# A change to a kernel

A Trainium2 kernel in raw Bass. Each change is traced through the code before it is run; then its result is given, and at the end why.

## The inputs

From the reference program:

~~~python
kernel_name = 'mk_vit_tower_cls_d1_tok_img768_r4_0b9cc5'
~~~

The reference program's inputs, by name, type and shape:

~~~text
x: float32 [16, 3, 96, 96]
cls_tok: float32 [1, 1, 192]
L0_tok_ln_gamma: float32 [3840]
L0_tok_ln_beta: float32 [3840]
L0_tok_W: float32 [192, 3840]
L0_tok_b: float32 [192]
L0_attn_wq: float32 [192, 192]
L0_attn_wk: float32 [192, 192]
L0_attn_wv: float32 [192, 192]
L0_attn_wo: float32 [192, 192]
L0_ffn_Wg: float32 [8, 192]
L0_ffn_bg: float32 [8]
L0_ffn_Wqkv: float32 [576, 192]
L0_ffn_bqkv: float32 [576]
L0_ffn_Wproj: float32 [192, 192]
L0_ffn_bproj: float32 [192]
L0_ffn_A: float32 [8, 16, 192]
L0_ffn_ba: float32 [8, 16]
L0_ffn_Bm: float32 [8, 576, 16]
L0_ffn_bb: float32 [8, 576]
~~~

## The kernel

This version passes the check below.

~~~python
from contextlib import ExitStack
import concourse.bass as bass
from concourse import mybir
from concourse.alu_op_type import AluOpType as ALU
F32 = mybir.dt.float32
F32R = mybir.dt.float32r
BF16 = mybir.dt.bfloat16
U32 = mybir.dt.uint32
ACT = mybir.ActivationFunctionType
AX_X = mybir.AxisListType.X
P = 128
IMG = 16
CH = 3
GRID = 6
ROWS = 2 * GRID
WINS = GRID + 1
NPATCH = GRID * GRID
SEQ = NPATCH + 1
DIM = 192
HEADS = 12
HD = DIM // HEADS
EXP = 8
RANK = 16
TILES = IMG // 2
SLOT = 64
PDIM = 16 * 16 * 5 * CH
LN_EPS = 1e-5
LIN = DIM + EXP + 1
KB = DIM - P + EXP + 1
HALF = IMG // 2 * NPATCH
PAIR = 4 * HD
SMAX_SCALE = HD ** -0.5
C_ID = 0
C_SELW = C_ID + P
C_SELB = C_SELW + P
C_STACK = C_SELB + P
C_COS = C_STACK + 64
C_SIN = C_COS + HD
C_TOK = C_SIN + HD
C_NTOK = C_TOK + 1
C_ONE = C_NTOK + 1
C_W0 = C_ONE + 1
C_W1 = C_W0 + 1
C_SELS = C_W1 + 1
C_IOTA = C_SELS + 2
C_HALF = C_IOTA + EXP
C_MEAN = C_HALF + TILES
C_MASK = C_MEAN + 1
C_N = C_MASK + 6 * SEQ
L_QKV1 = 0
L_O1 = L_QKV1 + 2 * 3 * DIM
L_QKV2 = L_O1 + 2 * DIM
L_AR = L_QKV2 + 3 * 3 * DIM
L_P2 = L_AR + 2 * (P + EXP)
L_BAR = L_P2 + 2 * DIM
L_BP = L_BAR + P + EXP
L_N = L_BP + DIM
def vit_tower(nc, x, tokw, tokgb, lnb, cls, lw, con, out):
    with ExitStack() as ctx:
        def sb(name, shape, dt=F32):
            return ctx.enter_context(nc.sbuf_tensor(name, shape, dt))
        def sem(name):
            return ctx.enter_context(nc.semaphore(name))
        xin = sb("xin", [P, CH, IMG * ROWS * WINS])
        xh = sb("xh", [P, CH, IMG * ROWS * WINS], F32R)
        xl = sb("xl", [P, CH, IMG * ROWS * WINS], F32R)
        xsum = sb("xsum", [P, IMG * ROWS * WINS])
        xsq = sb("xsq", [P, 2, IMG * ROWS * WINS])
        win = sb("win", [P, CH, 10, DIM])
        wg = sb("wg", [P, 2, 10, DIM])
        ws = sb("ws", [P, CH, 8, 3 * P], F32R)
        gb = sb("gb", [P, CH * 10, 2])
        brow = sb("brow", [1, DIM + P])
        clsT = sb("clsT", [P, 2])
        cn = sb("cn", [P, C_N])
        mk = sb("mk", [P, P + 6 * SEQ], BF16)
        lws = sb("lws", [P, L_N])
        eT = sb("eT", [P, 2, TILES, P])
        rows = sb("rows", [P, DIM])
        wmean = sb("wmean", [P, DIM])
        stT = sb("stT", [P, TILES, P])
        bmrep = sb("bmrep", [P, DIM])
        st = sb("st", [P, 8, TILES])
        hid = sb("hid", [P, TILES, DIM])
        hbase = sb("hbase", [P, 2, DIM])
        bns = sb("bns", [P, 2, 6])
        mv = sb("mv", [P, 2, 4])
        xn = sb("xn", [P, 2, LIN + 7])
        xT = sb("xT", [P, 2, P])
        xwT = sb("xwT", [P, P])
        hwT = sb("hwT", [P, P])
        hal = sb("hal", [P, P + EXP])
        rt = sb("rt", [P, 8, EXP])
        rti = sb("rti", [P, EXP], U32)
        hw = sb("hw", [P, P])
        rc = win[:, 0, 0:2].rearrange("p a (g d) -> p (a g) d", d=HD)
        rs = win[:, 0, 2:4].rearrange("p a (g d) -> p (a g) d", d=HD)
        qr = sb("qr", [P, 2, 24, 32])
        vs = sb("vs", [P, 2, HEADS, 32])
        qT = sb("qT", [P, 2, 3, P])
        kT = sb("kT", [P, 2, 3, P])
        pr = sb("pr", [P, 6, 2, SLOT])
        mx = sb("mx", [P, HEADS])
        pT = sb("pT", [P, 6, 2, SLOT])
        rec = sb("rec", [P, 2, HEADS])
        oT = sb("oT", [P, 2, P])
        pso = ctx.enter_context(nc.psum_tensor("pso", [P, 2, 512], F32))
        ppt = ctx.enter_context(nc.psum_tensor("ppt", [P, 2, 512], F32))
        bank = [pso[:, 0, :], pso[:, 1, :], ppt[:, 0, :], ppt[:, 1, :]]
        bank += [ctx.enter_context(nc.psum_tensor(f"bank{i}", [P, 512], F32)) for i in range(4, 8)]
        ident = cn[:, C_ID:C_ID + P]
        identb = mk[:, 0:P]
        maskb = mk[:, P:P + 6 * SEQ]
        d_x = [sem(f"d_x{c}") for c in range(CH)]
        d_w = [sem(f"d_w{c}") for c in range(CH)]
        d_gb, d_cn, d_misc, d_lw, d_out = sem("d_gb"), sem("d_cn"), sem("d_misc"), sem("d_lw"), sem("d_out")
        v_fill = sem("v_fill")
        v_wg = sem("v_wg")
        v_xl = sem("v_xl")
        v_wl = sem("v_wl")
        v_rows = sem("v_rows")
        v_rep = sem("v_rep")
        v_var = sem("v_var")
        v_eT = sem("v_eT")
        v_rep2 = sem("v_rep2")
        v_self = sem("v_self")
        v_mv = sem("v_mv")
        v_xn = sem("v_xn")
        v_rope = sem("v_rope")
        g_qr = sem("g_qr")
        g_bias = sem("g_bias")
        a_kt = sem("a_kt")
        a_qr = sem("a_qr")
        v_p = sem("v_p")
        v_pn = sem("v_pn")
        v_h = sem("v_h")
        v_lg = sem("v_lg")
        v_hw = sem("v_hw")
        a_xh = sem("a_xh")
        a_wh = sem("a_wh")
        a_sq = sem("a_sq")
        a_eT = sem("a_eT")
        a_stT = sem("a_stT")
        a_xt = sem("a_xt")
        a_v = sem("a_v")
        a_qt = sem("a_qt")
        a_e = sem("a_e")
        a_pt = sem("a_pt")
        a_ot = sem("a_ot")
        a_re = sem("a_re")
        a_hw = sem("a_hw")
        g_fill = sem("g_fill")
        g_sum = sem("g_sum")
        g_rstd0 = sem("g_rstd0")
        g_rstd = sem("g_rstd")
        p_emb = sem("p_emb")
        p_rows = sem("p_rows")
        p_st = sem("p_st")
        p_sp = sem("p_sp")
        p_rep = sem("p_rep")
        p_ht = sem("p_ht")
        p_xt = sem("p_xt")
        p_qk = sem("p_qk")
        p_v = sem("p_v")
        p_qt = sem("p_qt")
        p_kt = sem("p_kt")
        p_s = sem("p_s")
        p_pt = sem("p_pt")
        p_o = sem("p_o")
        p_pr = sem("p_pr")
        p_ar = sem("p_ar")
        p_hw = sem("p_hw")
        block = ctx.enter_context(nc.Block())
        UNITS = 2 * TILES
        def gv(c):
            return gb[:, 10 * c:10 * c + 10, 0:1].to_broadcast([P, 10, DIM])
        @block.sync
        def _(sp):
            sp.dma_start(gb[:], tokgb).then_inc(d_gb, 16)
            for c in range(CH):
                sp.dma_start(win[:, c], tokw[:, c]).then_inc(d_w[c], 16)
            sp.dma_start(lws[:], lw).then_inc(d_lw, 16)
            for t in range(TILES):
                sp.wait_ge(v_h, TILES + t + 1)
                sp.dma_start(out[t], hid[:, t, :]).then_inc(d_out, 16)
            sp.wait_ge(d_out, 16 * TILES)
        @block.gpsimd
        def _(pool):
            nc.gpsimd.memset(qr[:], 0.0).then_inc(g_fill, 1)
            nc.gpsimd.memset(pr[:], 0.0).then_inc(g_fill, 1)
            nc.gpsimd.memset(pT[:], 0.0).then_inc(g_fill, 1)
            nc.gpsimd.memset(vs[:], 0.0).then_inc(g_fill, 1)
            nc.gpsimd.memset(xn[:], 1.0).then_inc(g_fill, 1)
            pool.wait_ge(d_cn, 16)
            nc.gpsimd.tensor_copy(mk[:, 0:P], cn[:, C_ID:C_ID + P])
            nc.gpsimd.tensor_copy(mk[:, P:P + 6 * SEQ], cn[:, C_MASK:C_N]).then_inc(g_fill, 1)
            pool.wait_ge(d_x[0], 16)
            pool.wait_ge(d_x[1], 16)
            nc.gpsimd.tensor_tensor(xsum[:], xin[:, 0], xin[:, 1], ALU.add).then_inc(g_sum, 1)
            pool.wait_ge(a_sq, 2)
            nc.gpsimd.tensor_tensor(xsq[:, 1], xsq[:, 0], xsq[:, 1], ALU.add).then_inc(g_sum, 1)
            pool.wait_ge(d_x[2], 16)
            pool.wait_ge(g_sum, 1)
            nc.gpsimd.tensor_tensor(xsum[:], xsum[:], xin[:, 2], ALU.add).then_inc(g_sum, 1)
            pool.wait_ge(a_sq, 3)
            pool.wait_ge(g_sum, 2)
            nc.gpsimd.tensor_tensor(xsq[:, 1], xsq[:, 1], xsq[:, 0], ALU.add).then_inc(g_sum, 1)
            pool.wait_ge(v_var, 1)
            nc.gpsimd.tensor_tensor(st[:, 3, :], st[:, 2, :], cn[:, C_HALF:C_HALF + TILES], ALU.pow).then_inc(g_rstd0, 1)
            def root(u):
                pool.wait_ge(v_mv, u + 1)
                if u >= 2:
                    pool.wait_ge(v_xn, u - 1)
                nc.gpsimd.tensor_tensor(mv[:, u % 2, 3:4], mv[:, u % 2, 2:3], cn[:, C_HALF:C_HALF + 1],
                                        ALU.pow).then_inc(g_rstd, 1)
            def rotate(u):
                h = HD // 2
                pool.wait_ge(v_rope, u + 1)
                if u >= 2:
                    pool.wait_ge(p_kt, u - 1)
                nc.gpsimd.tensor_tensor(qr[:, u % 2, :, 0:h], rc[:, :, 0:h], rs[:, :, h:HD], ALU.subtract)
                nc.gpsimd.tensor_tensor(qr[:, u % 2, :, h:HD], rc[:, :, h:HD], rs[:, :, 0:h], ALU.add).then_inc(g_qr, 1)
            def add_bias(u):
                pool.wait_ge(v_xn, u + 1)
                pool.wait_ge(d_lw, 16)
                nc.gpsimd.tensor_tensor(hid[:, u % TILES, :], hid[:, u % TILES, :], lws[:, L_BP:L_BP + DIM],
                                        ALU.add).then_inc(g_bias, 1)
            for u in range(UNITS):
                if u < TILES:
                    root(u)
                if u + 1 >= TILES and u + 1 < UNITS:
                    root(u + 1)
                    add_bias(u + 1)
                if u < TILES:
                    rotate(u)
        @block.scalar
        def _(act):
            for c in range(CH):
                act.dma_start(xin[:, c], x[:, c]).then_inc(d_x[c], 16)
                if c == 0:
                    act.dma_start(cn[:], con).then_inc(d_cn, 16)
            act.dma_start(brow[:], lnb).then_inc(d_misc, 16)
            act.dma_start(clsT[:], cls).then_inc(d_misc, 16)
            for c in range(CH):
                act.wait_ge(d_x[c], 16)
                nc.scalar.activation(xh[:, c], xin[:, c], ACT.Copy).then_inc(a_xh, 1)
                act.wait_ge(v_wg, c + 1)
                nc.scalar.activation(ws[:, c, :, 0:P], wg[:, c % 2, 0:8, 0:P], ACT.Copy)
                nc.scalar.activation(ws[:, c, :, 2 * P:2 * P + 64], wg[:, c % 2, 0:8, P:DIM], ACT.Copy).then_inc(a_wh, 1)
                if c == 2:
                    act.wait_ge(g_sum, 2)
                nc.scalar.activation(xsq[:, c % 2], xin[:, c], ACT.Square).then_inc(a_sq, 1)
            act.wait_ge(v_fill, 3)
            act.wait_ge(p_st, 1)
            for i in range(2):
                nc.scalar.activation(
                    stT[:, 4 * i:4 * i + 4, :].rearrange("p t (s q) -> p t s q", s=2)[:, :, :, 0:NPATCH],
                    bank[5 + i][:, 0:HALF].rearrange("p (t s q) -> p t s q", t=4, s=2), ACT.Copy).then_inc(a_stT, 1)
            act.wait_ge(p_emb, 1)
            for i in range(2):
                nc.scalar.activation(
                    eT[:, 0, 4 * i:4 * i + 4, :].rearrange("p t (s q) -> p t s q", s=2)[:, :, :, 0:NPATCH],
                    bank[i][:, 0:HALF].rearrange("p (t s q) -> p t s q", t=4, s=2), ACT.Copy).then_inc(a_eT, 1)
            def xt_evac(u):
                act.wait_ge(p_xt, u + 1)
                if u >= 1:
                    act.wait_ge(p_v, u)
                nc.scalar.activation(xT[0:64, 1, :], bank[4][0:64, 3 * P:4 * P], ACT.Copy)
                nc.scalar.activation(xT[:, 0, :], bank[4][:, 2 * P:3 * P], ACT.Copy).then_inc(a_xt, 1)
            def router_exp(u):
                act.wait_ge(v_lg, u - TILES + 1)
                nc.scalar.activation(rt[:, 2, :], rt[:, 1, :], ACT.Exp, accum_out=rt[:, 3, 0:1]).then_inc(a_re, 1)
            def hw_evac(u):
                act.wait_ge(p_hw, u - TILES + 1)
                nc.scalar.activation(xwT[0:KB, :], bank[5][0:KB, P:2 * P], ACT.Copy)
                nc.scalar.activation(hwT[:], bank[5][:, 0:P], ACT.Copy).then_inc(a_hw, 1)
            def qr_evac(u):
                act.wait_ge(p_qk, u + 1)
                act.wait_ge(p_kt, u - 1)
                nc.scalar.activation(qr[:, u % 2, :, 0:HD], bank[6][:, 0:2 * DIM].rearrange("p (g d) -> p g d", d=HD),
                                     ACT.Copy).then_inc(a_qr, 1)
            def v_evac(u):
                act.wait_ge(g_fill, 4)
                act.wait_ge(p_v, u + 1)
                if u >= 2:
                    act.wait_ge(p_o, u - 1)
                v = vs[:, u % 2].rearrange("p (n s) d -> p n (s d)", s=2)
                for s in range(2):
                    at = s * (32 + HD)
                    e = nc.scalar.activation(v[:, :, at:at + HD], bank[7][:, 0:DIM].rearrange(
                        "p (n s d) -> p n s d", s=2, d=HD)[:, :, s, :], ACT.Copy)
                e.then_inc(a_v, 1)
            def qkt_evac(u):
                act.wait_ge(p_qt, u + 1)
                if u >= 2:
                    act.wait_ge(p_s, u - 1)
                nc.scalar.activation(qT[:, u % 2].rearrange("p b t -> p (b t)"), bank[5][:, 0:3 * P],
                                     ACT.Copy).then_inc(a_qt, 1)
                act.wait_ge(p_kt, u + 1)
                nc.scalar.activation(kT[:, u % 2].rearrange("p b t -> p (b t)"), bank[6][:, 0:3 * P],
                                     ACT.Copy).then_inc(a_kt, 1)
            def exps(u):
                act.wait_ge(v_p, u + 1)
                nc.scalar.activation(pr[:, :, :, 0:SEQ], pr[:, :, :, 0:SEQ], ACT.Exp, scale=SMAX_SCALE).then_inc(a_e, 1)
            def pt_evac(u):
                act.wait_ge(g_fill, 3)
                act.wait_ge(p_pt, u + 1)
                if u >= 1:
                    act.wait_ge(p_o, u)
                nc.scalar.activation(pT[:].rearrange("p (y b) s q -> p y (b s) q", y=2)[:, :, :, 0:SEQ],
                                     ppt[:, :, 0:3 * P].rearrange("p y (g q) -> p y g q", q=SLOT)[:, :, :, 0:SEQ],
                                     ACT.Copy).then_inc(a_pt, 1)
            def o_evac(u):
                act.wait_ge(p_o, u + 1)
                if u >= 1:
                    act.wait_ge(p_pr, u)
                for k, n in ((0, P), (1, 64)):
                    e = nc.scalar.activation(oT[0:n, k, :].rearrange("p (i q) -> p i q", i=2),
                                             ppt[0:n, :, SLOT * k:SLOT * k + SLOT], ACT.Copy)
                e.then_inc(a_ot, 1)
            for u in range(UNITS + 2):
                a, b = u - 1, u - 2
                if TILES <= u < UNITS:
                    xt_evac(u)
                if 0 <= a < UNITS:
                    qkt_evac(a)
                if b >= 0:
                    pt_evac(b)
                if u < TILES:
                    xt_evac(u)
                if TILES <= u < UNITS:
                    router_exp(u)
                if 0 <= a < UNITS:
                    exps(a)
                if b >= 0:
                    o_evac(b)
                if TILES <= u < UNITS:
                    hw_evac(u)
                    qr_evac(u)
                if u < UNITS:
                    v_evac(u)
        @block.vector
        def _(dve):
            made = [0]
            def mark(ins):
                ins.then_inc(v_self, 1)
                made[0] += 1
                return made[0]
            def after(n):
                dve.wait_ge(v_self, n)
            nc.vector.memset(bank[4][:, 0:DIM], 0.0).then_inc(v_fill, 1)
            nc.vector.memset(bank[5][:, 0:HALF], 0.0)
            nc.vector.memset(bank[6][:, 0:HALF], 0.0).then_inc(v_fill, 1)
            z = mark(nc.vector.memset(stT[:], 0.0))
            nc.vector.memset(eT[:], 0.0).then_inc(v_fill, 1)
            dve.wait_ge(d_gb, 16)
            for c in range(CH):
                dve.wait_ge(d_w[c], 16)
                m = mark(nc.vector.tensor_tensor(wg[:, c % 2], win[:, c], gv(c), ALU.mult))
                after(m)
                for half in range(2):
                    lo, hi = (64, 128) if half == 0 else (0, 64)
                    ctr = wg[lo:hi, c % 2, half:4:2, :]
                    n = mark(nc.vector.tensor_tensor(ctr, ctr, wg[lo:hi, c % 2, 8:10, :], ALU.add))
                after(n)
                nc.vector.tensor_copy(rt[:, 0, 0:1], wg[:, c % 2, 0, 0:1]).then_inc(v_wg, 1)
                dve.wait_ge(a_xh, c + 1)
                nc.vector.tensor_tensor(xl[:, c], xin[:, c], xh[:, c].bitcast(F32), ALU.subtract).then_inc(v_xl, 1)
                dve.wait_ge(a_wh, c + 1)
                nc.vector.tensor_tensor(ws[:, c, :, P:2 * P], wg[:, c % 2, 0:8, 0:P],
                                        ws[:, c, :, 0:P].bitcast(F32), ALU.subtract)
                nc.vector.tensor_tensor(ws[:, c, :, 2 * P + 64:3 * P], wg[:, c % 2, 0:8, P:DIM],
                                        ws[:, c, :, 2 * P:2 * P + 64].bitcast(F32), ALU.subtract).then_inc(v_wl, 1)
            dve.wait_ge(p_rows, 1)
            nc.vector.tensor_copy(rows[:], bank[4][:, 0:DIM]).then_inc(v_rows, 1)
            dve.wait_ge(p_rep, 1)
            nc.vector.tensor_scalar(wmean[:], bank[4][:, 0:DIM], cn[:, C_MEAN:C_MEAN + 1], None, ALU.mult)
            m_rep = mark(nc.vector.tensor_copy(bmrep[:], bank[4][:, DIM:2 * DIM]))
            dve.wait_ge(d_misc, 32)
            after(z)
            cl = eT[:].rearrange("p c t (s q) -> p c t s q", s=2)
            for k in range(2):
                nc.vector.tensor_copy(cl[:, k, :, :, NPATCH],
                                      clsT[:, k:k + 1].unsqueeze(2).to_broadcast([P, TILES, 2]))
            dve.wait_ge(p_emb, 1)
            for i in range(2):
                nc.vector.tensor_copy(cl[:, 1, 4 * i:4 * i + 4, :, 0:NPATCH],
                                      bank[2 + i][:, 0:HALF].rearrange("p (t s q) -> p t s q", t=4, s=2)).then_inc(v_eT, 1)
            dve.wait_ge(p_sp, 1)
            dve.wait_ge(d_cn, 16)
            sp_ = bank[6][:, 0:2 * TILES].rearrange("p (t k) -> p k t", k=2)
            m = mark(nc.vector.tensor_copy(st[:, 0:2, :], sp_))
            after(m)
            m = mark(nc.vector.tensor_tensor(st[:, 4, :], st[:, 0, :], st[:, 0, :], ALU.mult))
            after(m)
            m = mark(nc.vector.tensor_tensor(st[:, 5, :], st[:, 1, :], st[:, 4, :], ALU.subtract))
            after(m)
            nc.vector.tensor_scalar(st[:, 2, :], st[:, 5, :], 0.0, LN_EPS, ALU.max, ALU.add).then_inc(v_var, 1)
            dve.wait_ge(g_rstd0, 1)
            m = mark(nc.vector.tensor_scalar(st[:, 6, :], st[:, 3, :], cn[:, C_TOK:C_TOK + 1],
                                             cn[:, C_NTOK:C_NTOK + 1], ALU.mult, ALU.add))
            after(m)
            after(m_rep)
            def token(u):
                dve.wait_ge(p_ht, u + 1)
                m = mark(nc.vector.scalar_tensor_tensor(hid[:, u, :], bank[5][:, 0:DIM], st[:, 6, u:u + 1],
                                                        bmrep[:], ALU.mult, ALU.add))
                after(m)
            def stats(u):
                if u >= TILES:
                    dve.wait_ge(v_h, u - TILES + 1)
                m = mark(nc.vector.bn_stats(bns[:, u % 2, :], hid[:, u % TILES, :]))
                after(m)
                m = mark(nc.vector.bn_aggr(mv[:, u % 2, 0:2], bns[:, u % 2, :]))
                after(m)
                nc.vector.tensor_scalar(mv[:, u % 2, 2:3], mv[:, u % 2, 1:2], LN_EPS, None, ALU.add).then_inc(v_mv, 1)
            def normalise(u):
                if u == 0:
                    dve.wait_ge(g_fill, 5)
                dve.wait_ge(g_rstd, u + 1)
                if u >= 2:
                    dve.wait_ge(p_xt, u - 1)
                if u >= TILES + 2:
                    dve.wait_ge(p_hw, u - TILES - 1)
                nc.vector.tensor_scalar(xn[:, u % 2, 0:DIM], hid[:, u % TILES, :], mv[:, u % 2, 0:1],
                                        mv[:, u % 2, 3:4], ALU.subtract, ALU.mult).then_inc(v_xn, 1)
            def rope(u):
                if u == 0:
                    dve.wait_ge(g_fill, 1)
                else:
                    dve.wait_ge(g_qr, u)
                dve.wait_ge(p_qk, u + 1)
                src = bank[6][:, 0:2 * DIM].rearrange("p (g d) -> p g d", d=HD)
                cos = cn[:, C_COS:C_COS + HD].unsqueeze(1).to_broadcast([P, 24, HD])
                sin = cn[:, C_SIN:C_SIN + HD].unsqueeze(1).to_broadcast([P, 24, HD])
                nc.vector.tensor_tensor(rc, src, cos, ALU.mult)
                nc.vector.tensor_tensor(rs, src, sin, ALU.mult).then_inc(v_rope, 1)
            def softmax_shift(u):
                dve.wait_ge(g_fill, 2)
                dve.wait_ge(p_s, u + 1)
                if u >= 1:
                    dve.wait_ge(p_pt, u)
                s = pso[:, :, 0:6 * SEQ].rearrange("p y (g k) -> p y g k", k=SEQ)
                m = mark(nc.vector.tensor_reduce(mx[:].rearrange("p (y g) -> p y g", y=2), s, AX_X, ALU.max))
                after(m)
                nc.vector.tensor_tensor(
                    pr[:].rearrange("p (y b) i k -> p y (b i) k", y=2)[:, :, :, 0:SEQ], s,
                    mx[:].rearrange("p (y g) -> p y g", y=2).unsqueeze(3).to_broadcast([P, 2, 6, SEQ]),
                    ALU.subtract).then_inc(v_p, 1)
            def divide(u):
                dve.wait_ge(a_e, u + 1)
                e = pr[:, :, :, 0:SEQ].rearrange("p g i k -> p (g i) k")
                m = mark(nc.vector.tensor_reduce(rec[:, 0, :], e, AX_X, ALU.add))
                after(m)
                m = mark(nc.vector.reciprocal(rec[:, 1, :], rec[:, 0, :]))
                after(m)
                nc.vector.tensor_tensor(e, e, rec[:, 1, :].unsqueeze(2).to_broadcast([P, HEADS, SEQ]),
                                        ALU.mult).then_inc(v_pn, 1)
            def residual(u):
                t = u % TILES
                dve.wait_ge(p_pr, u + 1)
                if u >= TILES:
                    dve.wait_ge(g_bias, u - TILES + 1)
                nc.vector.tensor_tensor(hid[:, t, :], hid[:, t, :], bank[4][:, 0:DIM],
                                        ALU.add).then_inc(v_h, 1)
            def router(u):
                n = u - TILES
                b = u % 2
                lg = hal[:, P:P + EXP]
                iota = cn[:, C_IOTA:C_IOTA + EXP]
                dve.wait_ge(p_ar, n + 1)
                dve.wait_ge(d_lw, 16)
                m = mark(nc.vector.tensor_tensor(hal[:], bank[4][:, 0:P + EXP], lws[:, L_BAR:L_BAR + P + EXP], ALU.add))
                after(m)
                m = mark(nc.vector.max(rt[:, 0, :], lg))
                after(m)
                nc.vector.tensor_scalar(rt[:, 1, :], lg, rt[:, 0, 0:1], None, ALU.subtract).then_inc(v_lg, 1)
                m = mark(nc.vector.max_index(rti[:], rt[:, 0, :], lg))
                after(m)
                m = mark(nc.vector.tensor_copy(rt[:, 5, 0:2], rti[:, 0:2]))
                after(m)
                nc.vector.tensor_scalar(rt[:, 6, :], iota, rt[:, 5, 0:1], 2.0, ALU.is_equal, ALU.mult)
                m = mark(nc.vector.tensor_scalar(rt[:, 7, :], iota, rt[:, 5, 1:2], 2.0, ALU.is_equal, ALU.mult))
                dve.wait_ge(a_re, n + 1)
                mr = mark(nc.vector.reciprocal(rt[:, 3, 1:2], rt[:, 3, 0:1]))
                after(m)
                m = mark(nc.vector.tensor_tensor(rt[:, 4, :], rt[:, 6, :], rt[:, 7, :], ALU.add))
                after(m)
                m = mark(nc.vector.scalar_tensor_tensor(xn[:, b, DIM:DIM + EXP], rt[:, 2, :], rt[:, 3, 1:2], rt[:, 4, :],
                                                        ALU.mult, ALU.mult))
                after(m)
                nc.vector.tensor_tensor(hw[:].rearrange("p (e r) -> p e r", r=RANK),
                                        hal[:, 0:P].rearrange("p (e r) -> p e r", r=RANK),
                                        xn[:, b, DIM:DIM + EXP].unsqueeze(2).to_broadcast([P, EXP, RANK]),
                                        ALU.mult).then_inc(v_hw, 1)
            for u in range(UNITS + 2):
                a, b = u - 1, u - 2
                if u < TILES:
                    token(u)
                    stats(u)
                    normalise(u)
                if TILES <= u < UNITS:
                    if u + 1 < UNITS:
                        stats(u + 1)
                    router(u)
                    if u + 1 < UNITS:
                        normalise(u + 1)
                if 0 <= a < UNITS:
                    softmax_shift(a)
                if u < TILES:
                    rope(u)
                if 0 <= a < UNITS:
                    divide(a)
                if b >= 0:
                    residual(b)
                if u == TILES - 1:
                    stats(TILES)
                    normalise(TILES)
        @block.tensor
        def _(pe):
            xhv = xh[:].rearrange("p c (i r m) -> p c i r m", r=ROWS, m=WINS)
            xlv = xl[:].rearrange("p c (i r m) -> p c i r m", r=ROWS, m=WINS)
            def cells(a):
                i0, i1 = (1, GRID) if a == 0 else (0, GRID - 1) if a == 3 else (0, GRID)
                r0 = 2 * i0 - 1 + a
                return i0, i1, slice(r0, r0 + 2 * (i1 - i0) - 1, 2)
            def moving(v, a, half, ih):
                return v[:, 8 * ih:8 * ih + 8, cells(a)[2], half:half + GRID]
            def patches(b, a):
                i0, i1, _ = cells(a)
                return b[:, 0:HALF].rearrange("p (n i j) -> p n i j", i=GRID, j=GRID)[:, :, i0:i1, :]
            pe.wait_ge(v_fill, 1)
            pe.wait_ge(d_gb, 16)
            def row_sums(c):
                for k in range(10):
                    n = 10 * c + k
                    g = n % 4
                    mm = pe.matmul(bank[4][32 * g:32 * g + 2, 0:DIM], gb[:, n, :], win[:, c, k, :],
                                   start=(n < 4), stop=(n >= CH * 10 - 4), tile_position=(0, 32 * g))
                return mm
            for c in range(CH):
                pe.wait_ge(d_w[c], 16)
                mm = row_sums(c)
                if c == CH - 1:
                    mm.then_inc(p_rows, 1)
                pe.wait_ge(v_xl, c + 1)
                pe.wait_ge(v_wl, c + 1)
                order = [*range(8)] if c < CH - 1 else [4, 5, 6, 7, 0, 1, 2, 3]
                for k in order:
                    kind, a2, half = k // 4, (k // 2) % 2, k % 2
                    a = 1 + a2 if kind == 0 else 3 * a2
                    first, last = c == 0 and k == 0, c == CH - 1 and k == order[-1]
                    for part, v, b0 in ((0, xhv, 0), (0, xlv, 0), (1, xhv, 0), (2, xhv, 2), (2, xlv, 2)):
                        for ih in range(2):
                            opens = first and v is xhv and part != 1
                            closes = last and ((part == 1) or (part == 2 and v is xlv))
                            mm = pe.matmul(patches(bank[b0 + ih], a), ws[:, c, k, part * P:(part + 1) * P],
                                           moving(v[:, c], a, half, ih), start=opens, stop=closes)
            mm.then_inc(p_emb, 1)
            pe.wait_ge(v_fill, 2)
            pe.wait_ge(d_cn, 16)
            pe.wait_ge(g_sum, 4)
            planes = [v.rearrange("p (i r m) -> p i r m", r=ROWS, m=WINS) for v in (xsum[:], xsq[:, 1])]
            for n, a in enumerate((1, 0, 3, 2)):
                for ih in range(2):
                    for g in range(4):
                        half = g % 2
                        w = C_ONE if a in (0, 3) else C_W0 + half
                        mm = pe.matmul(patches(bank[5 + ih][32 * g:32 * g + 1, :], a), cn[:, w:w + 1],
                                       moving(planes[g // 2], a, half, ih), start=(n == 0), stop=(n == 3),
                                       tile_position=(0, 32 * g))
            mm.then_inc(p_st, 1)
            pe.wait_ge(v_rows, 1)
            pe.wait_ge(d_misc, 32)
            pe.matmul(bank[4][:, 0:DIM], cn[:, C_SELW:C_SELW + P], rows[:], start=True, stop=True)
            pe.matmul(bank[4][:, DIM:2 * DIM], cn[:, C_SELB:C_SELB + P], rows[:], start=True, stop=False)
            pe.matmul(bank[4][:, DIM:2 * DIM], brow[:, DIM:DIM + P], brow[:, 0:DIM],
                      start=False, stop=True).then_inc(p_rep, 1)
            pe.wait_ge(a_stT, 2)
            for t in range(TILES):
                mm = pe.matmul(bank[6][:, 2 * t:2 * t + 2], stT[:, t, :], cn[:, C_SELS:C_SELS + 2], start=True, stop=True)
            mm.then_inc(p_sp, 1)
            pe.wait_ge(a_eT, 2)
            pe.wait_ge(v_eT, 2)
            pe.wait_ge(d_lw, 16)
            def embed_token(u):
                if u >= 2:
                    pe.wait_ge(a_qt, u - 1)
                pe.transpose(bank[5][:, 0:P], eT[:, 0, u, :], ident)
                pe.matmul(bank[5][:, P:DIM], eT[:, 1, u, :], cn[:, C_STACK:C_STACK + 64], start=False, stop=False,
                          skip_group_check=True)
                pe.matmul(bank[5][:, 0:DIM], stT[:, u, :], wmean[:], start=False, stop=True,
                          skip_group_check=True).then_inc(p_ht, 1)
            def x_transpose(u):
                pe.wait_ge(v_xn, u + 1)
                if u >= 3:
                    pe.wait_ge(v_h, u - 2)
                pe.transpose(bank[4][:, 2 * P:3 * P], xn[:, u % 2, 0:P], ident)
                pe.transpose(bank[4][0:64, 3 * P:4 * P], xn[:, u % 2, P:DIM], ident).then_inc(p_xt, 1)
            def qk_rotary(u):
                w = lws[:, L_QKV1:L_O1].rearrange("p (k n) -> p k n", k=2)
                pe.wait_ge(a_xt, u + 1)
                if u >= 1:
                    pe.wait_ge(a_kt, u)
                pe.matmul(bank[6][:, 0:2 * DIM], xT[:, 0, :], w[:, 0, 0:2 * DIM], start=True, stop=False)
                pe.matmul(bank[6][:, 0:2 * DIM], xT[0:64, 1, :], w[0:64, 1, 0:2 * DIM],
                          start=False, stop=True).then_inc(p_qk, 1)
            def values(u):
                w = lws[:, L_QKV1:L_O1].rearrange("p (k n) -> p k n", k=2)
                if u >= 1:
                    pe.wait_ge(a_v, u)
                pe.matmul(bank[7][:, 0:DIM], xT[:, 0, :], w[:, 0, 2 * DIM:3 * DIM], start=True, stop=False)
                pe.matmul(bank[7][:, 0:DIM], xT[0:64, 1, :], w[0:64, 1, 2 * DIM:3 * DIM],
                          start=False, stop=True).then_inc(p_v, 1)
            def low_rank(u):
                pe.wait_ge(a_xt, u + 1)
                w = lws[:, L_AR:L_P2].rearrange("p (k n) -> p k n", k=2)
                pe.matmul(bank[4][:, 0:P + EXP], xT[:, 0, :], w[:, 0], start=True, stop=False)
                pe.matmul(bank[4][:, 0:P + EXP], xT[0:64, 1, :], w[0:64, 1], start=False, stop=True).then_inc(p_ar, 1)
            def qk_direct(u):
                pe.wait_ge(a_kt, u)
                pe.matmul(bank[6][:, 0:2 * DIM], xT[:, 0, :], lws[:, L_QKV2:L_QKV2 + 2 * DIM], start=True, stop=False)
            def v_direct(u):
                pe.wait_ge(a_v, u)
                pe.matmul(bank[7][:, 0:DIM], xT[:, 0, :], lws[:, L_QKV2 + 2 * DIM:L_QKV2 + 3 * DIM],
                          start=True, stop=False)
            def qkv_experts(u):
                w = lws[:, L_QKV2:L_AR].rearrange("p (k n) -> p k n", k=3)
                pe.wait_ge(a_hw, u - TILES + 1)
                pe.matmul(bank[6][:, 0:2 * DIM], xwT[0:KB, :], w[0:KB, 1, 0:2 * DIM], start=False, stop=False)
                pe.matmul(bank[6][:, 0:2 * DIM], hwT[:], w[:, 2, 0:2 * DIM], start=False, stop=True).then_inc(p_qk, 1)
                pe.matmul(bank[7][:, 0:DIM], xwT[0:KB, :], w[0:KB, 1, 2 * DIM:3 * DIM], start=False, stop=False)
                pe.matmul(bank[7][:, 0:DIM], hwT[:], w[:, 2, 2 * DIM:3 * DIM], start=False, stop=True).then_inc(p_v, 1)
            def hw_transpose(u):
                pe.wait_ge(v_hw, u - TILES + 1)
                pe.wait_ge(a_qt, u)
                pe.transpose(bank[5][:, 0:P], hw[:], ident)
                pe.transpose(bank[5][0:KB, P:2 * P], xn[:, u % 2, P:LIN], ident).then_inc(p_hw, 1)
            def qk_transpose(u):
                if u < TILES:
                    pe.wait_ge(g_qr, u + 1)
                else:
                    pe.wait_ge(a_qr, u - TILES + 1)
                q = qr[:, u % 2].rearrange("p (k b g) d -> p k b (g d)", k=2, b=3)
                if u + 1 < TILES:
                    pe.wait_ge(v_mv, u + 2)
                for b in range(3):
                    mm = pe.transpose(bank[5][:, b * P:(b + 1) * P], q[:, 0, b, :], ident)
                mm.then_inc(p_qt, 1)
                for b in range(3):
                    mm = pe.transpose(bank[6][:, b * P:(b + 1) * P], q[:, 1, b, :], ident)
                mm.then_inc(p_kt, 1)
            def scores(u, part):
                masked = u < TILES
                if part == 0:
                    pe.wait_ge(a_qt, u + 1)
                    pe.wait_ge(a_kt, u + 1)
                    if u >= 1:
                        pe.wait_ge(v_p, u)
                    if masked:
                        pe.wait_ge(g_fill, 6)
                        for y in range(2):
                            pe.matmul(bank[y][:, 0:6 * SEQ], identb, maskb, start=True, stop=True,
                                      skip_group_check=True)
                for n in range(3 * part, 3 * part + 3):
                    b, i = n // 2, n % 2
                    for r in range(4):
                        y, s = r // 2, r % 2
                        col = (2 * b + i) * SEQ
                        mm = pe.matmul(bank[y][SLOT * s:SLOT * s + SLOT, col:col + SEQ],
                                       qT[32 * r:32 * r + HD, u % 2, b, SLOT * i:SLOT * i + SLOT],
                                       kT[32 * r:32 * r + HD, u % 2, b, SLOT * i:SLOT * i + SEQ],
                                       start=not masked, stop=True,
                                       tile_position=(32 * r, SLOT * s), skip_group_check=True)
                if part == 1:
                    mm.then_inc(p_s, 1)
            def p_transpose(u):
                pe.wait_ge(v_pn, u + 1)
                if u >= 1:
                    pe.wait_ge(a_ot, u)
                for g in range(6):
                    mm = pe.transpose(bank[2 + g // 3][:, (g % 3) * P:(g % 3) * P + P],
                                      pr[:, g].rearrange("p i k -> p (i k)"), ident)
                mm.then_inc(p_pt, 1)
            def attend(u):
                pe.wait_ge(a_pt, u + 1)
                pe.wait_ge(a_v, u + 1)
                for g in range(6):
                    y, b = g // 3, g % 3
                    c, k = g % 4, g // 4
                    for s in range(2):
                        for i in range(2):
                            mm = pe.matmul(bank[2 + i][32 * c:32 * c + 32, SLOT * k:SLOT * k + SLOT],
                                           vs[SLOT * i:SLOT * i + SEQ, u % 2, 4 * b + 2 * y + s, :],
                                           pT[SLOT * i:SLOT * i + SEQ, g, s, :],
                                           start=(s == 0), stop=(s == 1), tile_position=(SLOT * i, 32 * c))
                mm.then_inc(p_o, 1)
            def project(u):
                pe.wait_ge(a_ot, u + 1)
                if u + 2 < UNITS:
                    pe.wait_ge(a_xt, u + 3)
                if TILES <= u + 2 < UNITS:
                    pe.wait_ge(v_lg, u + 3 - TILES)
                if u >= 1:
                    pe.wait_ge(v_h, u)
                at = L_O1 if u < TILES else L_P2
                for k, n in ((0, P), (1, 64)):
                    mm = pe.matmul(bank[4][:, 0:DIM], oT[0:n, k, :], lws[0:n, at + k * DIM:at + (k + 1) * DIM],
                                   start=(k == 0), stop=(k == 1))
                mm.then_inc(p_pr, 1)
            for u in range(UNITS + 2):
                a, b = u - 1, u - 2
                layer1, layer2 = u < TILES, TILES <= u < UNITS
                if layer1:
                    embed_token(u)
                if layer2:
                    x_transpose(u)
                if 0 <= a < UNITS:
                    qk_transpose(a)
                if b >= 0:
                    p_transpose(b)
                if layer2:
                    low_rank(u)
                if 0 <= a < UNITS:
                    scores(a, 0)
                if layer1:
                    x_transpose(u)
                if 0 <= a < UNITS:
                    scores(a, 1)
                if layer1:
                    qk_rotary(u)
                if layer2:
                    qk_direct(u)
                if b >= 0:
                    attend(b)
                if layer1:
                    values(u)
                if layer2:
                    hw_transpose(u)
                    v_direct(u)
                if b >= 0:
                    project(b)
                if layer2:
                    qkv_experts(u)
def shape_constants():
    import numpy as np
    c = np.zeros((P, C_N), np.float32)
    tok = np.arange(P) % SLOT
    real = (tok < NPATCH).astype(np.float32)
    c[:, C_ID:C_ID + P] = np.eye(P)
    for g in range(4):
        c[32 * g, C_SELW:C_SELW + P] = 1
        c[32 * g + 1, C_SELB:C_SELB + P] = real
        c[32 * g, C_SELS + g // 2] = 1 / PDIM
    c[0, C_MEAN] = c[32, C_MEAN] = -1 / PDIM
    c[:, C_STACK:C_STACK + 64] = np.tile(np.eye(64), (2, 1))
    pos = np.where(tok < NPATCH, tok + 1, 0).astype(np.float32)
    freq = np.float32(10000.0) ** (-np.arange(0, HD, 2, dtype=np.float32) / HD)
    ang = (pos[:, None] * freq[None, :]).astype(np.float32)
    c[:, C_COS:C_COS + HD] = np.tile(np.cos(ang), (1, 2))
    c[:, C_SIN:C_SIN + HD] = np.tile(np.sin(ang), (1, 2))
    c[:, C_TOK], c[:, C_NTOK], c[:, C_ONE] = real, 1 - real, 1
    right = np.arange(P) >= 64
    c[:, C_W0], c[:, C_W1] = 1 + right, 2 - right
    c[:, C_IOTA:C_IOTA + EXP] = np.arange(EXP)
    c[:, C_HALF:C_HALF + TILES] = -0.5
    place = np.r_[np.arange(1, SEQ), 0]
    hidden = np.where(place[None, :] > place[:, None], np.float32(-1e30), np.float32(0))
    for s in range(2):
        c[SLOT * s:SLOT * s + SEQ, C_MASK:C_N] = np.tile(hidden, (1, 6))
    return c
def kernel(**inputs):
    import numpy as np
    import concourse.bacc as bacc
    from concourse.bass_utils import run_bass_kernel_spmd
    a = {k: np.asarray(v) for k, v in inputs.items()}
    x = a["x"].reshape(IMG, CH, ROWS, 8, GRID, 2, 8)
    xp = np.zeros((2, 8, 8, CH, IMG, ROWS, WINS), np.float32)
    xp[1, :, :, :, :, :, 0:GRID] = x[:, :, :, :, :, 0].transpose(3, 5, 1, 0, 2, 4)
    xp[0, :, :, :, :, :, 1:WINS] = x[:, :, :, :, :, 1].transpose(3, 5, 1, 0, 2, 4)
    xp = xp.reshape(P, CH, IMG * ROWS * WINS)
    def tok_tiles(w):
        w = w.reshape(-1, 2, 8, 16, 5, CH)
        t = np.zeros((2, 8, 8, CH, 10, w.shape[0]), np.float32)
        copy = {(0, 0): 1, (1, 1): 2, (0, 1): 3, (1, 0): 4}
        for k in range(8):
            kind, a2, half = k // 4, (k // 2) % 2, k % 2
            row = 1 + a2 if kind == 0 else 3 * a2
            s = w[:, row % 2, :, :, copy[(row // 2, half)], :].reshape(-1, 8, 2, 8, CH)
            t[:, :, :, :, k] = s.transpose(2, 1, 3, 4, 0)
        for a2 in range(2):
            s = w[:, a2, :, :, 0, :].reshape(-1, 8, 2, 8, CH).transpose(2, 1, 3, 4, 0)
            t[1, :, :, :, 8 + a2], t[0, :, :, :, 8 + a2] = s[0], s[1]
        return t.reshape(P, CH, 10, -1)
    tokw = tok_tiles(a["L0_tok_W"])
    tokgb = tok_tiles(np.stack([a["L0_tok_ln_gamma"], a["L0_tok_ln_beta"]])).reshape(P, CH * 10, 2)
    cls = np.zeros((P, 2), np.float32)
    cls[:, 0] = a["cls_tok"].reshape(DIM)[:P]
    cls[:DIM - P, 1] = a["cls_tok"].reshape(DIM)[P:]
    lnb = np.zeros((1, DIM + P), np.float32)
    lnb[0, :DIM] = a["L0_tok_b"]
    lnb[0, DIM:] = np.arange(P) % SLOT < NPATCH
    lw = np.zeros((P, L_N), np.float32)
    def put(at, w):
        n = w.shape[1]
        lw[:, at:at + n] = w[:P]
        lw[:w.shape[0] - P, at + n:at + 2 * n] = w[P:]
    halves = np.r_[np.arange(0, HD, 2), np.arange(1, HD, 2)]
    wq, wk = (a[f"L0_attn_{n}"].reshape(HEADS, HD, DIM)[:, halves].reshape(DIM, DIM) for n in ("wq", "wk"))
    put(L_QKV1, np.concatenate([wq, wk, a["L0_attn_wv"]]).T)
    wqkv = np.concatenate([a["L0_ffn_Wqkv"].T, a["L0_ffn_bb"], a["L0_ffn_bqkv"][None]])
    put(L_QKV2, wqkv)
    lw[:, L_QKV2 + 6 * DIM:L_AR] = a["L0_ffn_Bm"].transpose(0, 2, 1).reshape(EXP * RANK, 3 * DIM)
    put(L_AR, np.concatenate([a["L0_ffn_A"].reshape(EXP * RANK, DIM), a["L0_ffn_Wg"]]).T)
    for at, w in ((L_O1, a["L0_attn_wo"]), (L_P2, a["L0_ffn_Wproj"])):
        put(at, w.T.reshape(3, 2, 2, HD, DIM).transpose(1, 0, 2, 3, 4).reshape(DIM, DIM))
    lw[:, L_BAR:L_BAR + P] = a["L0_ffn_ba"].reshape(1, -1)
    lw[:, L_BAR + P:L_BP] = a["L0_ffn_bg"][None]
    lw[:, L_BP:L_N] = a["L0_ffn_bproj"][None]
    arrays = {"in_x": xp, "in_tokw": tokw, "in_tokgb": tokgb, "in_b": lnb, "in_cls": cls,
              "in_lw": lw, "in_con": shape_constants()}
    arrays = {k: np.ascontiguousarray(v) for k, v in arrays.items()}
    nc = bacc.Bacc("TRN2", target_bir_lowering=False, num_devices=1)
    args = [nc.dram_tensor(k, v.shape, mybir.dt.from_np(v.dtype), kind="ExternalInput").ap() for k, v in arrays.items()]
    out = nc.dram_tensor("out", (TILES, P, DIM), F32, kind="ExternalOutput").ap()
    vit_tower(nc, *args, out)
    got = run_bass_kernel_spmd(nc, [arrays], core_ids=[0]).results[0]["out"]
    got = got.reshape(IMG, SLOT, DIM)
    return np.concatenate([got[:, NPATCH:SEQ], got[:, 0:NPATCH]], axis=1)
~~~

## The check

Each version is built for the chip and then run in the instruction-level simulator with its race detector on. The run must end, and the outputs must be finite and agree with the reference within bounds. A version can fail by a data race, a semaphore race, a deadlock, NaN or inf, wrong values, a read of memory that it has not written, or a refusal by the build. The simulator fills memory that was never written with NaN and refuses most reads of bytes that still belong to an earlier tile. The race detector takes semaphore waits and drains, with what follows from them, as order. Queue order serves between TensorE's matmuls and transposes, except in the row-tile case below; on another engine it does not order a compute instruction's write after an earlier compute instruction's read, whatever the distance. It also counts as data races, when nothing orders them, two engines on one PSUM bank and 32-partition quadrant, reads included; two matmuls from different row tiles of one tiling mode into one bank and quadrant; and two Pool instructions in which different Q7 cores both read or both write the same 16 partitions, the cores being counted from each operand's start partition. A wait on an engine's compute instruction covers its earlier compute instructions. Most reads of SBUF or PSUM bytes last written under another tensor's name are refused, padding included.

## Change 1, to the kernel above

~~~diff
--- before.py
+++ after.py
@@ -320,14 +320,12 @@
                 e.then_inc(a_ot, 1)
             for u in range(UNITS + 2):
                 a, b = u - 1, u - 2
-                if TILES <= u < UNITS:
+                if u < UNITS:
                     xt_evac(u)
                 if 0 <= a < UNITS:
                     qkt_evac(a)
                 if b >= 0:
                     pt_evac(b)
-                if u < TILES:
-                    xt_evac(u)
                 if TILES <= u < UNITS:
                     router_exp(u)
                 if 0 <= a < UNITS:
@@ -493,12 +491,11 @@
                                         hal[:, 0:P].rearrange("p (e r) -> p e r", r=RANK),
                                         xn[:, b, DIM:DIM + EXP].unsqueeze(2).to_broadcast([P, EXP, RANK]),
                                         ALU.mult).then_inc(v_hw, 1)
+            token(0)
+            stats(0)
+            normalise(0)
             for u in range(UNITS + 2):
                 a, b = u - 1, u - 2
-                if u < TILES:
-                    token(u)
-                    stats(u)
-                    normalise(u)
                 if TILES <= u < UNITS:
                     if u + 1 < UNITS:
                         stats(u + 1)
@@ -511,11 +508,13 @@
                     rope(u)
                 if 0 <= a < UNITS:
                     divide(a)
+                if u < TILES:
+                    if u + 1 < TILES:
+                        token(u + 1)
+                    stats(u + 1)
+                    normalise(u + 1)
                 if b >= 0:
                     residual(b)
-                if u == TILES - 1:
-                    stats(TILES)
-                    normalise(TILES)
         @block.tensor
         def _(pe):
             xhv = xh[:].rearrange("p c (i r m) -> p c i r m", r=ROWS, m=WINS)
@@ -617,13 +616,12 @@
                 w = lws[:, L_AR:L_P2].rearrange("p (k n) -> p k n", k=2)
                 pe.matmul(bank[4][:, 0:P + EXP], xT[:, 0, :], w[:, 0], start=True, stop=False)
                 pe.matmul(bank[4][:, 0:P + EXP], xT[0:64, 1, :], w[0:64, 1], start=False, stop=True).then_inc(p_ar, 1)
-            def qk_direct(u):
+            def qkv_direct(u):
+                w = lws[:, L_QKV2:L_QKV2 + 3 * DIM]
                 pe.wait_ge(a_kt, u)
-                pe.matmul(bank[6][:, 0:2 * DIM], xT[:, 0, :], lws[:, L_QKV2:L_QKV2 + 2 * DIM], start=True, stop=False)
-            def v_direct(u):
+                pe.matmul(bank[6][:, 0:2 * DIM], xT[:, 0, :], w[:, 0:2 * DIM], start=True, stop=False)
                 pe.wait_ge(a_v, u)
-                pe.matmul(bank[7][:, 0:DIM], xT[:, 0, :], lws[:, L_QKV2 + 2 * DIM:L_QKV2 + 3 * DIM],
-                          start=True, stop=False)
+                pe.matmul(bank[7][:, 0:DIM], xT[:, 0, :], w[:, 2 * DIM:3 * DIM], start=True, stop=False)
             def qkv_experts(u):
                 w = lws[:, L_QKV2:L_AR].rearrange("p (k n) -> p k n", k=3)
                 pe.wait_ge(a_hw, u - TILES + 1)
@@ -643,37 +641,35 @@
                     pe.wait_ge(a_qr, u - TILES + 1)
                 q = qr[:, u % 2].rearrange("p (k b g) d -> p k b (g d)", k=2, b=3)
                 if u + 1 < TILES:
-                    pe.wait_ge(v_mv, u + 2)
+                    pe.wait_ge(v_xn, u + 2)
                 for b in range(3):
                     mm = pe.transpose(bank[5][:, b * P:(b + 1) * P], q[:, 0, b, :], ident)
                 mm.then_inc(p_qt, 1)
                 for b in range(3):
                     mm = pe.transpose(bank[6][:, b * P:(b + 1) * P], q[:, 1, b, :], ident)
                 mm.then_inc(p_kt, 1)
-            def scores(u, part):
+            def scores(u):
+                pe.wait_ge(a_qt, u + 1)
+                pe.wait_ge(a_kt, u + 1)
+                if u >= 1:
+                    pe.wait_ge(v_p, u)
                 masked = u < TILES
-                if part == 0:
-                    pe.wait_ge(a_qt, u + 1)
-                    pe.wait_ge(a_kt, u + 1)
-                    if u >= 1:
-                        pe.wait_ge(v_p, u)
-                    if masked:
-                        pe.wait_ge(g_fill, 6)
-                        for y in range(2):
-                            pe.matmul(bank[y][:, 0:6 * SEQ], identb, maskb, start=True, stop=True,
-                                      skip_group_check=True)
-                for n in range(3 * part, 3 * part + 3):
-                    b, i = n // 2, n % 2
-                    for r in range(4):
-                        y, s = r // 2, r % 2
-                        col = (2 * b + i) * SEQ
-                        mm = pe.matmul(bank[y][SLOT * s:SLOT * s + SLOT, col:col + SEQ],
-                                       qT[32 * r:32 * r + HD, u % 2, b, SLOT * i:SLOT * i + SLOT],
-                                       kT[32 * r:32 * r + HD, u % 2, b, SLOT * i:SLOT * i + SEQ],
-                                       start=not masked, stop=True,
-                                       tile_position=(32 * r, SLOT * s), skip_group_check=True)
-                if part == 1:
-                    mm.then_inc(p_s, 1)
+                if masked:
+                    pe.wait_ge(g_fill, 6)
+                    for y in range(2):
+                        pe.matmul(bank[y][:, 0:6 * SEQ], identb, maskb, start=True, stop=True,
+                                  skip_group_check=True)
+                for b in range(3):
+                    for i in range(2):
+                        for r in range(4):
+                            y, s = r // 2, r % 2
+                            col = (2 * b + i) * SEQ
+                            mm = pe.matmul(bank[y][SLOT * s:SLOT * s + SLOT, col:col + SEQ],
+                                           qT[32 * r:32 * r + HD, u % 2, b, SLOT * i:SLOT * i + SLOT],
+                                           kT[32 * r:32 * r + HD, u % 2, b, SLOT * i:SLOT * i + SEQ],
+                                           start=not masked, stop=True,
+                                           tile_position=(32 * r, SLOT * s), skip_group_check=True)
+                mm.then_inc(p_s, 1)
             def p_transpose(u):
                 pe.wait_ge(v_pn, u + 1)
                 if u >= 1:
@@ -701,19 +697,16 @@
                     pe.wait_ge(a_xt, u + 3)
                 if TILES <= u + 2 < UNITS:
                     pe.wait_ge(v_lg, u + 3 - TILES)
-                if u >= 1:
-                    pe.wait_ge(v_h, u)
                 at = L_O1 if u < TILES else L_P2
                 for k, n in ((0, P), (1, 64)):
                     mm = pe.matmul(bank[4][:, 0:DIM], oT[0:n, k, :], lws[0:n, at + k * DIM:at + (k + 1) * DIM],
                                    start=(k == 0), stop=(k == 1))
                 mm.then_inc(p_pr, 1)
+            embed_token(0)
             for u in range(UNITS + 2):
                 a, b = u - 1, u - 2
                 layer1, layer2 = u < TILES, TILES <= u < UNITS
-                if layer1:
-                    embed_token(u)
-                if layer2:
+                if u < UNITS:
                     x_transpose(u)
                 if 0 <= a < UNITS:
                     qk_transpose(a)
@@ -722,24 +715,20 @@
                 if layer2:
                     low_rank(u)
                 if 0 <= a < UNITS:
-                    scores(a, 0)
-                if layer1:
-                    x_transpose(u)
-                if 0 <= a < UNITS:
-                    scores(a, 1)
+                    scores(a)
                 if layer1:
                     qk_rotary(u)
-                if layer2:
-                    qk_direct(u)
                 if b >= 0:
                     attend(b)
+                if u + 1 < TILES:
+                    embed_token(u + 1)
+                if layer2:
+                    hw_transpose(u)
+                    qkv_direct(u)
+                if b >= 0:
+                    project(b)
                 if layer1:
                     values(u)
-                if layer2:
-                    hw_transpose(u)
-                    v_direct(u)
-                if b >= 0:
-                    project(b)
                 if layer2:
                     qkv_experts(u)
 def shape_constants():
~~~

### Trace

1. Hunks in order.
 - ACT loop: `xt_evac(u)` now comes first in both layers (bank 4 cols 256:512, `xT`, `a_xt`).
 - DVE loop: `token/stats/normalise(0)` move before the loop, and those for u+1 now run after `divide(a)` and before `residual(b)` (bank 5, `hid`, `bns`, `mv`, `xn`, `v_mv`, `v_xn`). `stats/normalise(TILES)` also moves before `residual`.
 - PE: `qkv_direct` merges `qk_direct` and `v_direct` (banks 6, 7; waits `a_kt`, `a_v`).
 - PE: `qk_transpose` waits `v_xn, u + 2` instead of `v_mv, u + 2`.
 - PE: `scores` is one piece.
 - PE: `project` loses `if u >= 1: pe.wait_ge(v_h, u)` (bank 4).
 - PE loop: `embed_token(u + 1)` follows `attend`, `x_transpose(u)` comes first, and `values(u)` follows `project(b)`.

2. ACT move: can `xt_evac(u)` in front of `qkt_evac(u-1)` stall? For u=3 it waits `p_xt` ≥ 4, from `x_transpose(3)`, first in PE trip 3, and `p_v` ≥ 3, from `values(2)`, last in PE trip 2. `values(2)` needs `a_v` ≥ 2, from ACT trip 1. Neither needs anything later in ACT trip 3, so it closes.

3. DVE trip 3: `softmax_shift(2)`, `rope(3)`, `divide(2)`, `token(4)`, `stats(4)`, `normalise(4)`, `residual(1)`. `rope(3)` needs `p_qk` ≥ 4, after `scores(2)` on PE. `divide(2)` needs `a_e` ≥ 3, from ACT trip 3. `token(4)` needs `p_ht` ≥ 5, from `embed_token(4)` after `attend(1)`. `attend(1)` needs `pt_evac(1)`, whose `v_pn` ≥ 2 came in DVE trip 2. `normalise(4)` needs `g_rstd` ≥ 5: Pool's `root(4)` follows `rotate(3)`, which needs `v_rope` ≥ 4, already given. No circle is present.

4. Layer boundary, trip 7. Pool runs `root(7)`, `root(8)`, `add_bias(8)`, `rotate(7)`. `root(8)` needs `v_mv` ≥ 9, from `stats(8)` in DVE trip 7 after `rope(7)`. `rope(7)` needs `g_qr` ≥ 7, from the previous Pool trip. `add_bias(8)` needs `v_xn` ≥ 9, from `normalise(8)`, which needs only `g_rstd` 9 and `p_xt` 7. Then `rotate(7)` serves PE trip 8. The loop progresses. `stats(8)` waits `v_h` ≥ 1 before reading `hid[:, 0]`.

5. Bank 5. Does `embed_token(4)` in trip 3 overwrite q transposes still being read? It waits `a_qt` ≥ 3, exactly `qkt_evac(2)`. Does `qk_transpose(3)` in trip 4 meet `token(4)`? `x_transpose(4)` has already waited `v_xn` ≥ 5, and `normalise(4)` follows `token(4)` on DVE. First trip: `embed_token(1)` has no `a_qt` wait, but `x_transpose(0)` waited `v_xn` ≥ 1, after `token(0)`'s read, and no q transpose exists yet. Closed.

6. `xn` and `mv`: `normalise(u+1)` waits `p_xt` ≥ u, and from `normalise(TILES + 2)` on also `p_hw` for `hw_transpose`, so slot reuse is ordered. The `mv` rewrite comes after `after(m)` on `bn_stats`, whose wait covers the earlier `normalise` read of that slot. No fault here.

7. `x_transpose` writes bank 4, which `residual` also reads. At u=5 it waits `v_h` ≥ 3, i.e. `residual(2)`, the consumer of `project(2)` issued in trip 4. That is the latest outstanding one, so the same-bank pair is ordered. `project(3)` in trip 5 then waits `a_xt` ≥ 6 before writing beside the ACT reads.

8. `qkv_direct(8)` in trip 8: `a_kt` ≥ 8 comes from `qkt_evac(7)` and `a_v` ≥ 8 from `v_evac(7)` in ACT trip 7. `hw_transpose(8)` needs `v_hw` ≥ 1 from `router(8)`, which runs before `softmax_shift(7)` and needs `p_ar`, already issued by PE, and `a_re`. `a_re` follows `pt_evac(6)`, supplied by `p_transpose(6)` ahead of `low_rank(8)`. Good. `xT` reads stay protected, since `xt_evac(9)` waits `p_v` ≥ 9.

9. `scores` keeps all its waits (`a_qt`, `a_kt`, `v_p`, `g_fill`). The row-tile layout is unchanged: r=0,1 go to bank 0 and r=2,3 to bank 1, with s choosing 64 output partitions, so two row tiles do not share a bank and quadrant.

10. Removed wait in `project`: what orders `project(b)`'s write of bank 4 after `residual(b-1)`'s read of `bank[4][:, 0:DIM]`? For 1 ≤ b ≤ 13, the same PE trip opens with `x_transpose(b+2)`, which waits `v_h` ≥ b. That is exactly the removed value: for b=1, `x_transpose(3)` waits `v_h` ≥ 1; for b=13, `x_transpose(15)` waits `v_h` ≥ 13.

11. b=14, trip 16: there is no `x_transpose`. `project(14)` waits `a_ot` ≥ 15 from `o_evac(14)`. ACT trip 16 ran `exps(15)` before it, and `exps(15)` waits `v_p` ≥ 16 from `softmax_shift(15)` in DVE trip 16. `residual(13)` was in DVE trip 15, so it is covered through that chain.

12. b=15, trip 17. `project(15)` needs `residual(14)` finished (`v_h` ≥ 15). DVE trip 16 is `softmax_shift(15)`, `divide(15)` (→ `v_pn` 16), `residual(14)` (→ `v_h` 15). PE trip 17 is `p_transpose(15)` (`v_pn` ≥ 16), `attend(15)` (`a_pt` ≥ 16, `a_v` ≥ 16), `project(15)` (`a_ot` ≥ 16). Both `if u + 2 < UNITS` waits are off, since 17 is not below 16. On ACT, trip 17 is `pt_evac(15)` (`p_pt` 16, `p_o` 15) and `o_evac(15)` (`p_o` 16, `p_pr` 15), with no `exps(16)`. The latest DVE event reaching PE or ACT is therefore `v_pn` = 16, given by `divide(15)`, before `residual(14)`. `p_pr` 15 is PE's own and says only that the read may begin. SP waits on `v_h`, but PE waits on nothing that SP issues after those waits.

13. `residual(14)` reads bank 4, partitions 0–127, while `project(15)` may write the same columns with `start=True`. The Trainium skill's PSUM page says engines must be guarded by semaphore per bank and quadrant, and a TensorE write meeting a VectorE read there is a collision. `residual(14)` normally finishes while the p transposes, evacuations and attend run, so values would likely be right, but no wait expresses that. The detector judges order by waits, so this pair stands unordered on every schedule.

14. Ranking: no deadlock, stale read or illegal operand was found in steps 2 to 9. The one fault is the tail pair, `residual(14)` against `project(15)`, on bank 4. The forecast is a data race reported in the last trip.

Verdict before the run: it fails with a data race (chance of passing: 6 in 100).

### Result

The version failed with a data race.

~~~text
PsumBankConflict: PSUM bank conflict (core 0): PE WRITE(bank4) and the earlier DVE READ(bank4) both use PSUM bank 4, partitions 0-31, and nothing orders them: the earlier instruction is DVE instruction #309 and engine PE is only synchronized with DVE instructions through #308.
Prior Instruction I-1333 : DVE TensorTensor wait:S[g_bias]>=7 out=[dt.float32@hid_set+1152:[[1536, 128], [1, 192]]] in=[dt.float32@hid_set+1152:[[1536, 128], [1, 192]], dt.float32@bank4_set:[[512, 128], [1, 192]]] op=AluOpType.add  update:S[v_h]++1
Current Instruction I-3130 :  PE Matmult wait:S[a_ot]>=16 out=[dt.float32@bank4_set:[[512, 128], [1, 192]]] in=[dt.float32@lws_set+3536:[[4248, 128], [1, 192]], dt.float32@oT_set:[[256, 128], [1, 128]]] start_tensor_calc=True stop_tensor_calc=False tile_size=(128, 128) tile_position=(0, 0) 
~~~

## Trying a fix

Step 12 found this pair. The message's DVE instruction #309, waiting `g_bias` at 7, is `residual(14)`; the Matmult waiting `a_ot` at 16 is `project(15)`. PE's #308 fits `divide(15)`. A repair needs `v_h` ≥ 15 before that write.

~~~diff
--- before.py
+++ after.py
@@ -698,4 +698,6 @@
                 if TILES <= u + 2 < UNITS:
                     pe.wait_ge(v_lg, u + 3 - TILES)
+                if u + 2 >= UNITS:
+                    pe.wait_ge(v_h, u)
                 at = L_O1 if u < TILES else L_P2
                 for k, n in ((0, P), (1, 64)):
~~~

The wait returns only for `project(14)` and `project(15)`, which have no later `x_transpose` in front of them; the others keep that order through `x_transpose`. `project(15)` now waits for `residual(14)`, which needs `p_pr` 15 and `g_bias` 7, both given without it, so no circle arises. The next `v_h` increment follows `p_pr` 16 and so the wait. What remains is a fault hidden after the last matmuls, where little code is left. Chance of passing: 95 in 100.

The patched version passed the check.

The run confirms that the tail wait orders the pair; the patched version was not run on a chip. It cures the fault and keeps the whole change otherwise. For `project(14)` the wait repeats an order that step 11 already found, so `if u + 1 == UNITS:` would be narrower, though no run tried that.

## Why change 1 failed

The deciding rule, in the check's text and the Trainium skill's PSUM page, is that a PE write and a DVE read on one bank and quadrant need an order. Before the change `if u >= 1: pe.wait_ge(v_h, u)` gave it for every `project` after the first, the drain included. The chip does not arbitrate such an overlap. On a chip the read likely finishes during the transposes, evacuations and attend, but no wait ensures it, and no run on a chip was made.

The trace in hindsight. The forecast was right. Step 12 decided it by listing what still reaches PE and ACT in the last trip, and step 13 named the exact pair. Steps 10 and 11 correctly cleared b = 1 to 13 and b = 14. In the patched version the moved `xt_evac`, the early `token`/`stats`/`normalise`, the layer boundary, `qkv_direct` and the joined `scores` all pass in the simulator once the tail wait stands.

To carry over. When a semaphore wait is dropped because another call in the software-pipelined loop makes the same wait, check the fill and drain trips where that call does not run. List the last event of the other engine that still reaches the instruction that lost the wait.
